# A change to a kernel

A Trainium2 kernel in Tile for eight cores. Each change is traced through the code before it is run; then its result is given, and at the end why.

## The inputs

From the reference program:

~~~python
kernel_name = 'mk_xattn_ffn_d1_seqx_r4_77a25b'
~~~

The reference program's inputs, by name, type and shape, before any split over the cores:

~~~text
x: bfloat16 [4, 1024, 256]
ctx_1024: bfloat16 [4, 154, 256]
L0_xattn_ln_m_g: bfloat16 [256]
L0_xattn_ln_m_b: bfloat16 [256]
L0_xattn_ln_l_g: bfloat16 [256]
L0_xattn_ln_l_b: bfloat16 [256]
L0_xattn_Wq: bfloat16 [256, 1024]
L0_xattn_Wkv: bfloat16 [256, 2048]
L0_xattn_Wout: bfloat16 [1024, 256]
L0_ffn_Wg: bfloat16 [256, 8]
L0_ffn_bg: bfloat16 [8]
L0_ffn_W1: bfloat16 [8, 256, 1024]
L0_ffn_b1: bfloat16 [8, 1024]
L0_ffn_W2: bfloat16 [8, 1024, 256]
L0_ffn_b2: bfloat16 [8, 256]
~~~

## The kernel

This version passes the check below.

~~~python
from concourse import mybir, bass
from concourse.replica_groups import get_cc_xor_peer_info
F32 = mybir.dt.float32
BF = mybir.dt.bfloat16
AF = mybir.ActivationFunctionType
ALU = mybir.AluOpType
AX = mybir.AxisListType
def input_shard_spec():
    return {
        "x": (("core_a", "core_b"), None, None),
        "ctx_1024": (("core_a", "core_b"), None, None),
        "L0_xattn_Wq": (None, "hbm"),
        "L0_xattn_Wout": ("hbm", None),
    }
def kernel(tc, ins, outs):
    nc = tc.nc
    out = outs[0][:, :, :].flatten_outer_dims()
    x, ctx = ins["x"], ins["ctx_1024"]
    KT_SIZES = [128] * 9 + [26]
    with (
        tc.sbuf_pool(name="const", bufs=1) as cp,
        tc.sbuf_pool(name="work", bufs=2) as wp,
        tc.sbuf_pool(name="pp", bufs=4) as ppool,
        tc.psum_pool(name="ps", bufs=2) as ps,
        tc.psum_pool(name="po", bufs=1) as po,
        tc.psum_pool(name="pg", bufs=2) as pg,
    ):
        pid = nc.sync.partition_id()
        h = pid % 2
        own0 = nc.sync.snap(h * 512)
        oth0 = nc.sync.snap(512 - h * 512)
        idn = cp.tile([128, 128], BF, name="idn")
        nc.gpsimd.memset(idn[:], 0.0)
        nc.gpsimd.affine_select(out=idn[:], in_=idn[:], pattern=[[-1, 128]], compare_op=ALU.not_equal, fill=1.0, base=0, channel_multiplier=1)
        xs = cp.tile([128, 8, 256], BF, name="xs")
        nc.sync.dma_start(out=xs[:, 0:4, :], in_=x[0, bass.ds(oth0, 512), :].rearrange("(t p) d -> p t d", p=128))
        nc.sync.dma_start(out=xs[:, 4:8, :], in_=x[0, bass.ds(own0, 512), :].rearrange("(t p) d -> p t d", p=128))
        cs = cp.tile([128, 2, 256], BF, name="cs")
        nc.scalar.dma_start(out=cs[:, 0, :], in_=ctx[0, 0:128, :])
        nc.scalar.dma_start(out=cs[0:26, 1, :], in_=ctx[0, 128:154, :])
        gb = cp.tile([128, 4, 2], BF, name="gb")
        for i, nm in enumerate(("ln_l_g", "ln_l_b", "ln_m_g", "ln_m_b")):
            nc.scalar.dma_start(out=gb[:, i, :], in_=ins["L0_xattn_" + nm].rearrange("(k p) -> p k", p=128))
        gbf = cp.tile([128, 4, 2], F32, name="gbf")
        nc.vector.tensor_copy(gbf[:], gb[:])
        wq = cp.tile([128, 2, 512], BF, name="wq")
        nc.scalar.dma_start(out=wq[:], in_=ins["L0_xattn_Wq"].rearrange("(k p) n -> p k n", p=128))
        wk = cp.tile([128, 2, 512], BF, name="wk")
        wv = cp.tile([128, 2, 512], BF, name="wv")
        wkv = ins["L0_xattn_Wkv"].rearrange("(k p) n -> p k n", p=128)
        nc.sync.dma_start(out=wk[:], in_=wkv[:, :, bass.ds(own0, 512)])
        nc.sync.dma_start(out=wv[:], in_=wkv[:, :, bass.ds(nc.sync.snap(own0 + 1024), 512)])
        wo = cp.tile([128, 4, 256], BF, name="wo")
        nc.sync.dma_start(out=wo[:], in_=ins["L0_xattn_Wout"].rearrange("(j p) n -> p j n", p=128))
        wg = cp.tile([128, 2, 8], BF, name="wg")
        nc.sync.dma_start(out=wg[:], in_=ins["L0_ffn_Wg"].rearrange("(k p) n -> p k n", p=128))
        bgr = cp.tile([1, 8], BF, name="bgr")
        nc.sync.dma_start(out=bgr[:], in_=ins["L0_ffn_bg"][None, :])
        b2 = cp.tile([8, 256], BF, name="b2")
        nc.sync.dma_start(out=b2[:], in_=ins["L0_ffn_b2"][:, :])
        b1 = cp.tile([128, 8, 8], BF, name="b1")
        nc.sync.dma_start(out=b1[:], in_=ins["L0_ffn_b1"].rearrange("e (c p) -> p e c", p=128))
        b1f = cp.tile([128, 8, 8], F32, name="b1f")
        w1 = cp.tile([128, 8, 2, 1024], BF, name="w1")
        w2 = cp.tile([128, 8, 8, 256], BF, name="w2")
        for e in range(8):
            nc.sync.dma_start(out=w1[:, e, :, :], in_=ins["L0_ffn_W1"][e].rearrange("(k p) n -> p k n", p=128))
            nc.sync.dma_start(out=w2[:, e, :, :], in_=ins["L0_ffn_W2"][e].rearrange("(k p) n -> p k n", p=128))
        nc.gpsimd.tensor_copy(b1f[:], b1[:])
        def stats(src, n, parts, nm):
            mv = cp.tile([128, n, 2], F32, name=nm)
            for t in range(n):
                p = parts[t]
                st = wp.tile([128, 6], F32, name="st")
                nc.vector.bn_stats(out=st[0:p, :], in_=src(t)[0:p])
                nc.vector.bn_aggr(out=mv[0:p, t, :], in_=st[0:p, :])
            return mv
        def rstd(mv, n, a, b, nm):
            sd = cp.tile([128, n], F32, name=nm + "s")
            r = cp.tile([128, n], F32, name=nm + "r")
            nc.vector.tensor_scalar(out=sd[:], in0=mv[:, :, 1], scalar1=a, scalar2=b, op0=ALU.mult, op1=ALU.add)
            nc.scalar.activation(sd[:], sd[:], AF.Sqrt)
            nc.vector.reciprocal(r[:], sd[:])
            return r
        EPS = 1e-5
        latT = cp.tile([128, 2, 1178], BF, name="latT")
        mvx = stats(lambda t: xs[:, t, :], 8, [128] * 8, "mvx")
        rx = rstd(mvx, 8, 1.0 + EPS, EPS * EPS, "rx")
        mvc = cp.tile([128, 2, 2], F32, name="mvc")
        nc.vector.memset(mvc[:], 1.0)
        for t, p in ((0, 128), (1, 26)):
            st = wp.tile([128, 6], F32, name="st")
            nc.vector.bn_stats(out=st[0:p, :], in_=cs[0:p, t, :])
            nc.vector.bn_aggr(out=mvc[0:p, t, :], in_=st[0:p, :])
        rc = rstd(mvc, 2, 1.0, EPS, "rc")
        xh = cp.tile([128, 8, 256], BF, name="xh")
        ch = cp.tile([128, 2, 256], BF, name="ch")
        for t in range(8):
            nc.vector.tensor_scalar(out=xh[:, t, :], in0=xs[:, t, :], scalar1=mvx[:, t, 0:1], scalar2=rx[:, t:t + 1], op0=ALU.subtract, op1=ALU.mult)
        for t, p in ((0, 128), (1, 26)):
            nc.vector.tensor_scalar(out=ch[0:p, t, :], in0=cs[0:p, t, :], scalar1=mvc[0:p, t, 0:1], scalar2=rc[0:p, t:t + 1], op0=ALU.subtract, op1=ALU.mult)
        for g in range(2):
            tp = pg.tile([128, 2, 512], BF, name="g")
            for k in range(2):
                for t in range(4):
                    nc.tensor.transpose(tp[:, k, t * 128:(t + 1) * 128], xh[:, g * 4 + t, k * 128:(k + 1) * 128], idn[:])
            for k in range(2):
                nc.vector.tensor_scalar(out=latT[:, k, g * 512:(g + 1) * 512], in0=tp[:, k, :], scalar1=gbf[:, 0, k:k + 1], scalar2=gbf[:, 1, k:k + 1], op0=ALU.mult, op1=ALU.add)
        tp = pg.tile([128, 2, 512], BF, name="g")
        for k in range(2):
            nc.tensor.transpose(tp[:, k, 0:128], ch[:, 0, k * 128:(k + 1) * 128], idn[:])
            nc.tensor.transpose(tp[:, k, 128:154], ch[0:26, 1, k * 128:(k + 1) * 128], idn[0:26, 0:26])
        for k in range(2):
            nc.vector.tensor_scalar(out=latT[:, k, 1024:1178], in0=tp[:, k, 0:154], scalar1=gbf[:, 2, k:k + 1], scalar2=gbf[:, 3, k:k + 1], op0=ALU.mult, op1=ALU.add)
        QT = [cp.tile([128, 1024], BF, name=f"QT{j}") for j in range(4)]
        KT = [cp.tile([128, 1178], BF, name=f"KT{j}") for j in range(4)]
        V = cp.tile([128, 10, 8, 65], BF, name="V")
        nc.gpsimd.memset(V[:, :, :, 64:65], 1.0)
        def proj(dst, w, j, c0, n):
            g = pg.tile([128, 512], F32, name="g")
            for k in range(2):
                nc.tensor.matmul(g[:, 0:n], w[:, k, j * 128:(j + 1) * 128], latT[:, k, c0:c0 + n], start=(k == 0), stop=(k == 1))
            nc.vector.tensor_copy(dst[:, c0:c0 + n], g[:, 0:n])
        def vproj(t):
            p = KT_SIZES[t]
            g = pg.tile([128, 512], F32, name="g")
            for k in range(2):
                nc.tensor.matmul(g[0:p, :], latT[:, k, t * 128:t * 128 + p], wv[:, k, :], start=(k == 0), stop=(k == 1))
            nc.vector.tensor_copy(V[0:p, t, :, 0:64], g[0:p, :].rearrange("p (a b) -> p a b", a=8))
        def kproj(j):
            proj(KT[j], wk, j, 0, 512)
            proj(KT[j], wk, j, 512, 512)
            proj(KT[j], wk, j, 1024, 154)
        kproj(0)
        proj(QT[0], wq, 0, 0, 512)
        OT = [cp.tile([128, 512], BF, name=f"OT{j}") for j in range(4)]
        def attn(b, j, mid):
            O = [po.tile([128, 4, 65], F32, name=f"O{i}") for i in range(2)]
            for t in range(10):
                p = KT_SIZES[t]
                S = ps.tile([128, 2, 512], F32, name="S")
                for i in range(2):
                    nc.tensor.matmul(S[0:p, i, :], KT[j][64 * i:64 * i + 64, t * 128:t * 128 + p], QT[j][64 * i:64 * i + 64, b * 512:(b + 1) * 512], start=True, stop=True)
                P = ppool.tile([128, 2, 512], BF, name="P")
                nc.scalar.activation(P[0:p], S[0:p], AF.Exp, scale=0.125)
                if b == 0 and j == 0:
                    vproj(t)
                for i in range(2):
                    for q in range(4):
                        nc.tensor.matmul(O[i][:, q, :], P[0:p, i, q * 128:(q + 1) * 128], V[0:p, t, 2 * j + i, :], start=(t == 0 and q == 0), stop=(t == 9 and q == 3), skip_group_check=True)
                if t in mid:
                    mid[t]()
            On = wp.tile([128, 4, 128], BF, name="On")
            for i in range(2):
                r = wp.tile([128, 4, 1], F32, name="rl")
                nc.vector.reciprocal(r[:], O[i][:, :, 64:65])
                nc.vector.tensor_tensor(On[:, :, i * 64:(i + 1) * 64], O[i][:, :, 0:64], r[:].to_broadcast([128, 4, 64]), op=ALU.mult)
            g = pg.tile([128, 512], BF, name="g")
            for q in range(4):
                nc.tensor.transpose(g[:, q * 128:(q + 1) * 128], On[:, q, :], idn[:])
            nc.vector.tensor_copy(OT[j][:], g[:])
        def wout(dst_fn):
            for hf in range(2):
                g = pg.tile([128, 2, 256], F32, name="g")
                for qq in range(2):
                    q = hf * 2 + qq
                    for j in range(4):
                        nc.tensor.matmul(g[:, qq, :], OT[j][:, q * 128:(q + 1) * 128], wo[:, j, :], start=(j == 0), stop=(j == 3))
                dst_fn(hf, g)
        send = cp.tile([128, 4, 256], BF, name="send")
        recv = cp.tile([128, 4, 256], BF, name="recv")
        for j in range(4):
            mid = {}
            if j < 3:
                mid[2] = lambda j=j: kproj(j + 1)
                mid[5] = lambda j=j: proj(QT[j + 1], wq, j + 1, 0, 512)
            attn(0, j, mid)
        wout(lambda hf, g: nc.vector.tensor_copy(send[:, hf * 2:hf * 2 + 2, :], g[:]))
        for j in range(4):
            proj(QT[j], wq, j, 512, 512)
        with tc.collective(replica_groups=[list(range(8))], shared_outs=[recv[:]], sems=1) as cc:
            for arm in tc.SwitchCoreId([mybir.EngineType.Pool]):
                to = get_cc_xor_peer_info(arm.logical, 1, node_id_4=arm.node_id_4)
                cc.remote_dma(recv[:], send[:], remote_sem=cc.sems[0], pid=to.peer_pid, routing_id=to.peer_routing_id, dma_engine_mask=to.peer_dma_mask)
                back = get_cc_xor_peer_info(arm.logical ^ 1, 1, node_id_4=arm.node_id_4)
                cc.wait_inc(cc.sems[0], back.peer_dma_mask.bit_count(), acquire=[recv[:]])
        for j in range(4):
            attn(1, j, {})
        x1 = cp.tile([128, 4, 256], F32, name="x1")
        xr = cp.tile([128, 4, 256], F32, name="xr")
        nc.gpsimd.tensor_tensor(xr[:], xs[:, 4:8, :], recv[:], op=ALU.add)
        wout(lambda hf, g: nc.vector.tensor_tensor(x1[:, hf * 2:hf * 2 + 2, :], g[:], xr[:, hf * 2:hf * 2 + 2, :], op=ALU.add))
        mv2 = stats(lambda t: x1[:, t, :], 4, [128] * 4, "mv2")
        r2 = rstd(mv2, 4, 1.0, EPS, "r2")
        xn = cp.tile([128, 4, 256], BF, name="xn")
        for t in range(4):
            nc.vector.tensor_scalar(out=xn[:, t, :], in0=x1[:, t, :], scalar1=mv2[:, t, 0:1], scalar2=r2[:, t:t + 1], op0=ALU.subtract, op1=ALU.mult)
        xnT = cp.tile([128, 2, 512], BF, name="xnT")
        for k in range(2):
            g = pg.tile([128, 512], BF, name="g")
            for t in range(4):
                nc.tensor.transpose(g[:, t * 128:(t + 1) * 128], xn[:, t, k * 128:(k + 1) * 128], idn[:])
            nc.vector.tensor_copy(xnT[:, k, :], g[:])
        ones = cp.tile([1, 128], BF, name="ones")
        nc.gpsimd.memset(ones[:], 1.0)
        lg = cp.tile([128, 4, 8], F32, name="lg")
        g = pg.tile([128, 4, 8], F32, name="g")
        for t in range(4):
            nc.tensor.matmul(g[:, t, :], ones[:], bgr[:], start=True, stop=False)
            for k in range(2):
                nc.tensor.matmul(g[:, t, :], xnT[:, k, t * 128:(t + 1) * 128], wg[:, k, :], start=False, stop=(k == 1))
        nc.vector.tensor_copy(lg[:], g[:])
        mx = cp.tile([128, 4, 1], F32, name="mx")
        nc.vector.reduce_max(mx[:], lg[:], axis=AX.X)
        nc.vector.tensor_tensor(lg[:], lg[:], mx[:].to_broadcast([128, 4, 8]), op=ALU.subtract)
        ex = cp.tile([128, 4, 8], F32, name="ex")
        nc.scalar.activation(ex[:], lg[:], AF.Exp)
        se = cp.tile([128, 4, 1], F32, name="se")
        nc.vector.reduce_sum(se[:], ex[:], axis=AX.X)
        wt = cp.tile([128, 4, 1], F32, name="wt")
        nc.vector.reciprocal(wt[:], se[:])
        pri = cp.tile([128, 4, 8], F32, name="pri")
        for e in range(8):
            nc.gpsimd.memset(pri[:, :, e:e + 1], float(8 - e))
        oh = cp.tile([128, 4, 8], F32, name="oh")
        nc.vector.tensor_scalar(out=oh[:], in0=lg[:], scalar1=0.0, scalar2=None, op0=ALU.is_ge)
        nc.vector.tensor_tensor(oh[:], oh[:], pri[:], op=ALU.mult)
        nc.vector.reduce_max(mx[:], oh[:], axis=AX.X)
        nc.vector.tensor_tensor(oh[:], oh[:], mx[:].to_broadcast([128, 4, 8]), op=ALU.is_equal)
        ohw = cp.tile([128, 4, 8], F32, name="ohw")
        nc.vector.tensor_tensor(ohw[:], oh[:], wt[:].to_broadcast([128, 4, 8]), op=ALU.mult)
        ohb = cp.tile([128, 4, 8], BF, name="ohb")
        nc.vector.tensor_copy(ohb[:], oh[:])
        g = pg.tile([8, 512], BF, name="g")
        for t in range(4):
            nc.tensor.transpose(g[0:8, t * 128:(t + 1) * 128], ohb[:, t, :], idn[:])
        ohT = cp.tile([8, 512], BF, name="ohT")
        nc.vector.tensor_copy(ohT[:], g[:])
        for hf in range(2):
            g = pg.tile([128, 2, 256], F32, name="g")
            for qq in range(2):
                q = hf * 2 + qq
                nc.tensor.matmul(g[:, qq, :], ohT[:, q * 128:(q + 1) * 128], b2[:], start=True, stop=True)
                nc.vector.scalar_tensor_tensor(out=x1[:, q, :], in0=g[:, qq, :], scalar=wt[:, q, :], in1=x1[:, q, :], op0=ALU.mult, op1=ALU.add)
        for e in range(8):
            hT = wp.tile([128, 8, 512], BF, name="hT")
            for c in range(8):
                g = pg.tile([128, 512], F32, name="g")
                for k in range(2):
                    nc.tensor.matmul(g[:], w1[:, e, k, c * 128:(c + 1) * 128], xnT[:, k, :], start=(k == 0), stop=(k == 1))
                nc.scalar.activation(hT[:, c, :], g[:], AF.Silu, bias=b1f[:, e, c:c + 1])
            for hf in range(2):
                y = ps.tile([128, 2, 256], F32, name="S")
                for qq in range(2):
                    q = hf * 2 + qq
                    for c in range(8):
                        nc.tensor.matmul(y[:, qq, :], hT[:, c, q * 128:(q + 1) * 128], w2[:, e, c, :], start=(c == 0), stop=(c == 7))
                    nc.vector.scalar_tensor_tensor(out=x1[:, q, :], in0=y[:, qq, :], scalar=ohw[:, q, e:e + 1], in1=x1[:, q, :], op0=ALU.mult, op1=ALU.add)
        fin = cp.tile([128, 4, 256], BF, name="fin")
        nc.vector.tensor_copy(fin[:], x1[:])
        allf = cp.tile([128, 8, 4, 256], BF, name="allf")
        with tc.collective(replica_groups=[list(range(8))], shared_outs=[allf[:]], sems=1, stream="gather") as cc:
            for arm in tc.SwitchCoreId([mybir.EngineType.Pool]):
                rank = arm.logical % 8
                if rank == 0:
                    cc.wait_entry_barrier(synchronizes=[allf[:]])
                    nc.gpsimd.tensor_copy(allf[:, 0], fin[:])
                    n = sum(get_cc_xor_peer_info(arm.logical + r, r, node_id_4=arm.node_id_4).peer_dma_mask.bit_count() for r in range(1, 8))
                    cc.wait_inc(cc.sems[0], n, acquire=[allf[:]])
                    for r in range(8):
                        nc.gpsimd.dma_start(out=out[r * 512:(r + 1) * 512, :].rearrange("(t p) d -> p t d", p=128), in_=allf[:, r])
                else:
                    to = get_cc_xor_peer_info(arm.logical, rank, node_id_4=arm.node_id_4)
                    cc.remote_dma(allf[:, rank], fin[:], remote_sem=cc.sems[0], pid=to.peer_pid, routing_id=to.peer_routing_id, dma_engine_mask=to.peer_dma_mask)
~~~

## The check

Each version is built for the chip and then run in the instruction-level simulator with its race detector on. The run must end, and the outputs must be finite and agree with the reference within bounds. A version can fail by a data race, a semaphore race, a deadlock, NaN or inf, wrong values, a read of memory that it has not written, or a refusal by the build. The simulator fills memory that was never written with NaN and refuses most reads of bytes that still belong to an earlier tile. Tile gives a tile its slot at its first write; tiles of one tag take their slots in the order in which the code first writes them, while other ready work may be reordered; a deadlock over slots is found when the kernel is built.

## Change 1, to the kernel above

~~~diff
--- before.py
+++ after.py
@@ -1,7 +1,9 @@
+from contextlib import ExitStack
 from concourse import mybir, bass
 from concourse.replica_groups import get_cc_xor_peer_info
 F32 = mybir.dt.float32
 BF = mybir.dt.bfloat16
+I32 = mybir.dt.int32
 AF = mybir.ActivationFunctionType
 ALU = mybir.AluOpType
 AX = mybir.AxisListType
@@ -20,11 +22,12 @@
     with (
         tc.sbuf_pool(name="const", bufs=1) as cp,
         tc.sbuf_pool(name="work", bufs=2) as wp,
-        tc.sbuf_pool(name="pp", bufs=4) as ppool,
-        tc.psum_pool(name="ps", bufs=2) as ps,
-        tc.psum_pool(name="po", bufs=1) as po,
-        tc.psum_pool(name="pg", bufs=2) as pg,
+        ExitStack() as att,
     ):
+        ppool = att.enter_context(tc.sbuf_pool(name="pp", bufs=4))
+        ps = att.enter_context(tc.psum_pool(name="ps", bufs=2))
+        po = att.enter_context(tc.psum_pool(name="po", bufs=1))
+        pg = att.enter_context(tc.psum_pool(name="pg", bufs=2))
         pid = nc.sync.partition_id()
         h = pid % 2
         own0 = nc.sync.snap(h * 512)
@@ -56,8 +59,9 @@
         nc.sync.dma_start(out=wg[:], in_=ins["L0_ffn_Wg"].rearrange("(k p) n -> p k n", p=128))
         bgr = cp.tile([1, 8], BF, name="bgr")
         nc.sync.dma_start(out=bgr[:], in_=ins["L0_ffn_bg"][None, :])
-        b2 = cp.tile([8, 256], BF, name="b2")
-        nc.sync.dma_start(out=b2[:], in_=ins["L0_ffn_b2"][:, :])
+        b2 = cp.tile([128, 8, 2], BF, name="b2")
+        nc.sync.dma_start(out=b2[:], in_=ins["L0_ffn_b2"].rearrange("e (c p) -> p e c", p=128))
+        b2f = cp.tile([128, 8, 2], F32, name="b2f")
         b1 = cp.tile([128, 8, 8], BF, name="b1")
         nc.sync.dma_start(out=b1[:], in_=ins["L0_ffn_b1"].rearrange("e (c p) -> p e c", p=128))
         b1f = cp.tile([128, 8, 8], F32, name="b1f")
@@ -67,6 +71,22 @@
             nc.sync.dma_start(out=w1[:, e, :, :], in_=ins["L0_ffn_W1"][e].rearrange("(k p) n -> p k n", p=128))
             nc.sync.dma_start(out=w2[:, e, :, :], in_=ins["L0_ffn_W2"][e].rearrange("(k p) n -> p k n", p=128))
         nc.gpsimd.tensor_copy(b1f[:], b1[:])
+        nc.gpsimd.tensor_copy(b2f[:], b2[:])
+        pri = cp.tile([128, 4, 8], F32, name="pri")
+        for e in range(8):
+            nc.gpsimd.memset(pri[:, :, e:e + 1], float(8 - e))
+        onb = cp.tile([128, 128], BF, name="onb")
+        nc.gpsimd.memset(onb[:], 1.0)
+        tri = cp.tile([128, 128], BF, name="tri")
+        nc.gpsimd.memset(tri[:], 1.0)
+        nc.gpsimd.affine_select(out=tri[:], in_=tri[:], pattern=[[1, 128]], compare_op=ALU.is_gt, fill=0.0, base=0, channel_multiplier=-1)
+        iof = cp.tile([128, 512], F32, name="iof")
+        nc.gpsimd.iota(iof[:], pattern=[[1, 512]], base=0, channel_multiplier=0, allow_small_or_imprecise_dtypes=True)
+        xsT = cp.tile([128, 2, 1024], BF, name="xsT")
+        nc.gpsimd.memset(xsT[:, :, 512:1024], 0.0)
+        ye = [cp.tile([128, 2, 512], BF, name=f"ye{i}") for i in range(2)]
+        for i in range(2):
+            nc.gpsimd.memset(ye[i][:], 0.0)
         def stats(src, n, parts, nm):
             mv = cp.tile([128, n, 2], F32, name=nm)
             for t in range(n):
@@ -219,43 +239,89 @@
         nc.vector.reduce_sum(se[:], ex[:], axis=AX.X)
         wt = cp.tile([128, 4, 1], F32, name="wt")
         nc.vector.reciprocal(wt[:], se[:])
-        pri = cp.tile([128, 4, 8], F32, name="pri")
-        for e in range(8):
-            nc.gpsimd.memset(pri[:, :, e:e + 1], float(8 - e))
         oh = cp.tile([128, 4, 8], F32, name="oh")
         nc.vector.tensor_scalar(out=oh[:], in0=lg[:], scalar1=0.0, scalar2=None, op0=ALU.is_ge)
         nc.vector.tensor_tensor(oh[:], oh[:], pri[:], op=ALU.mult)
         nc.vector.reduce_max(mx[:], oh[:], axis=AX.X)
-        nc.vector.tensor_tensor(oh[:], oh[:], mx[:].to_broadcast([128, 4, 8]), op=ALU.is_equal)
-        ohw = cp.tile([128, 4, 8], F32, name="ohw")
-        nc.vector.tensor_tensor(ohw[:], oh[:], wt[:].to_broadcast([128, 4, 8]), op=ALU.mult)
-        ohb = cp.tile([128, 4, 8], BF, name="ohb")
-        nc.vector.tensor_copy(ohb[:], oh[:])
-        g = pg.tile([8, 512], BF, name="g")
-        for t in range(4):
-            nc.tensor.transpose(g[0:8, t * 128:(t + 1) * 128], ohb[:, t, :], idn[:])
-        ohT = cp.tile([8, 512], BF, name="ohT")
-        nc.vector.tensor_copy(ohT[:], g[:])
+        ohl = cp.tile([128, 4, 2, 8], BF, name="ohl")
+        nc.vector.tensor_tensor(ohl[:, :, 0, :], pri[:], mx[:].to_broadcast([128, 4, 8]), op=ALU.is_equal)
+        nc.vector.tensor_tensor(ohl[:, :, 1, :], pri[:], mx[:].to_broadcast([128, 4, 8]), op=ALU.is_lt)
+        cnt = pg.tile([1, 16], F32, name="g")
+        for t in range(4):
+            nc.tensor.matmul(cnt[:], onb[:, 0:1], ohl[:, t, :, :].rearrange("p a b -> p (a b)"), start=(t == 0), stop=(t == 3))
+        cum = pg.tile([128, 4, 8], F32, name="g")
+        nc.tensor.matmul(cum[:], tri[:], ohl[:, :, 0, :], start=True, stop=False, skip_group_check=True)
+        for t in range(3):
+            for u in range(t + 1, 4):
+                nc.tensor.matmul(cum[:, u, :], onb[:], ohl[:, t, 0, :], start=False, stop=False, skip_group_check=True)
+        for t in range(4):
+            for u in range(4):
+                nc.tensor.matmul(cum[:, u, :], onb[:], ohl[:, t, 1, :], start=False, stop=(t == 3 and u == 3), skip_group_check=True)
+        ci = cp.tile([1, 16], I32, name="ci")
+        nc.vector.tensor_scalar(out=ci[:, 0:8], in0=cnt[:, 0:8], scalar1=1.0, scalar2=None, op0=ALU.max)
+        nc.vector.tensor_copy(ci[:, 8:16], cnt[:, 8:16])
+        PE, ACT, DVE = mybir.EngineType.PE, mybir.EngineType.Activation, mybir.EngineType.DVE
+        _, n_pe = nc.values_load_multi_w_load_instructions(ci[0:1, 0:8], engines=[PE], min_val=1, max_val=512)
+        _, n_act = nc.values_load_multi_w_load_instructions(ci[0:1, 0:8], engines=[ACT], min_val=1, max_val=512)
+        cs2 = cp.tile([128, 4, 8], F32, name="cs2")
+        nc.vector.tensor_tensor(cs2[:], ohl[:, :, 0, :], cum[:], op=ALU.mult)
+        pos = cp.tile([128, 4, 1], F32, name="pos")
+        nc.vector.reduce_sum(pos[:], cs2[:], axis=AX.X)
+        G = cp.tile([128, 4, 512], BF, name="G")
+        for t in range(4):
+            nc.vector.tensor_scalar(out=G[:, t, :], in0=iof[:], scalar1=pos[:, t, :], scalar2=None, op0=ALU.is_equal)
+        for k in range(2):
+            g = pg.tile([128, 512], F32, name="g")
+            for t in range(4):
+                nc.tensor.matmul(g[:], xn[:, t, k * 128:(k + 1) * 128], G[:, t, :], start=(t == 0), stop=(t == 3))
+            nc.vector.tensor_copy(xsT[:, k, 0:512], g[:])
+        _, n_dve = nc.values_load_multi_w_load_instructions(ci[0:1, 0:8], engines=[DVE], min_val=1, max_val=512)
+        _, s_dve = nc.values_load_multi_w_load_instructions(ci[0:1, 8:16], engines=[DVE], min_val=0, max_val=512)
+        att.close()
+        mp = att.enter_context(tc.sbuf_pool(name="mp", bufs=2))
+        hp = att.enter_context(tc.psum_pool(name="hp", bufs=4))
+        yp = att.enter_context(tc.psum_pool(name="yp", bufs=2))
+        yT = cp.tile([128, 2, 1024], BF, name="yT")
+        GT = cp.tile([128, 4, 512], BF, name="GT")
+        for e in range(8):
+            xe = mp.tile([128, 2, 512], BF, name="xe")
+            nc.vector.tensor_copy(xe[:], xsT[:, :, bass.ds(s_dve[e], 512)])
+            rp = nc.tensor.shape_register(e % 4)
+            nc.tensor.move_shape([rp], [[(1, n_pe[e])]])
+            ra = nc.scalar.shape_register(e % 4)
+            nc.scalar.move_shape([ra], [[(1, n_act[e])]])
+            rv = nc.vector.shape_register(e % 4)
+            nc.vector.move_shape([rv], [[(1, n_dve[e])]])
+            hT = mp.tile([128, 8, 512], BF, name="hT")
+            for c in range(8):
+                g = hp.tile([128, 512], F32, name="h")
+                for k in range(2):
+                    nc.tensor.matmul(g[:].shape_from_register(rp), w1[:, e, k, c * 128:(c + 1) * 128], xe[:, k, :].shape_from_register(rp), start=(k == 0), stop=(k == 1))
+                nc.scalar.activation(hT[:, c, :].shape_from_register(ra), g[:].shape_from_register(ra), AF.Silu, bias=b1f[:, e, c:c + 1])
+            for k in range(2):
+                y = yp.tile([128, 512], F32, name=f"y{k}")
+                for c in range(8):
+                    nc.tensor.matmul(y[:].shape_from_register(rp), w2[:, e, c, k * 128:(k + 1) * 128], hT[:, c, :].shape_from_register(rp), start=(c == 0), stop=(c == 7))
+                nc.vector.tensor_scalar(out=ye[e % 2][:, k, :].shape_from_register(rv), in0=y[:].shape_from_register(rv), scalar1=b2f[:, e, k:k + 1], scalar2=None, op0=ALU.add)
+            nc.vector.tensor_copy(yT[:, :, bass.ds(s_dve[e], 512)], ye[e % 2][:])
+            if e < 4:
+                g = hp.tile([128, 512], BF, name="h")
+                for t in range(4):
+                    nc.tensor.transpose(g[:, t * 128:(t + 1) * 128], G[:, t, e * 128:(e + 1) * 128], idn[:])
+                nc.vector.tensor_copy(GT[:, e, :], g[:])
+        ys = cp.tile([128, 4, 256], BF, name="ys")
         for hf in range(2):
-            g = pg.tile([128, 2, 256], F32, name="g")
-            for qq in range(2):
-                q = hf * 2 + qq
-                nc.tensor.matmul(g[:, qq, :], ohT[:, q * 128:(q + 1) * 128], b2[:], start=True, stop=True)
-                nc.vector.scalar_tensor_tensor(out=x1[:, q, :], in0=g[:, qq, :], scalar=wt[:, q, :], in1=x1[:, q, :], op0=ALU.mult, op1=ALU.add)
-        for e in range(8):
-            hT = wp.tile([128, 8, 512], BF, name="hT")
-            for c in range(8):
-                g = pg.tile([128, 512], F32, name="g")
+            g = hp.tile([128, 2, 2, 128], BF, name="h")
+            for q in range(2):
                 for k in range(2):
-                    nc.tensor.matmul(g[:], w1[:, e, k, c * 128:(c + 1) * 128], xnT[:, k, :], start=(k == 0), stop=(k == 1))
-                nc.scalar.activation(hT[:, c, :], g[:], AF.Silu, bias=b1f[:, e, c:c + 1])
-            for hf in range(2):
-                y = ps.tile([128, 2, 256], F32, name="S")
-                for qq in range(2):
-                    q = hf * 2 + qq
-                    for c in range(8):
-                        nc.tensor.matmul(y[:, qq, :], hT[:, c, q * 128:(q + 1) * 128], w2[:, e, c, :], start=(c == 0), stop=(c == 7))
-                    nc.vector.scalar_tensor_tensor(out=x1[:, q, :], in0=y[:, qq, :], scalar=ohw[:, q, e:e + 1], in1=x1[:, q, :], op0=ALU.mult, op1=ALU.add)
+                    c0 = (hf * 2 + q) * 128
+                    nc.tensor.transpose(g[:, q, k, :], yT[:, k, c0:c0 + 128], idn[:])
+            nc.vector.tensor_copy(ys[:, hf * 2:hf * 2 + 2, :], g[:].rearrange("p a b c -> p a (b c)"))
+        for t in range(4):
+            g = hp.tile([128, 256], F32, name="h")
+            for q in range(4):
+                nc.tensor.matmul(g[:], GT[:, q, t * 128:(t + 1) * 128], ys[:, q, :], start=(q == 0), stop=(q == 3))
+            nc.vector.scalar_tensor_tensor(out=x1[:, t, :], in0=g[:], scalar=wt[:, t, :], in1=x1[:, t, :], op0=ALU.mult, op1=ALU.add)
         fin = cp.tile([128, 4, 256], BF, name="fin")
         nc.vector.tensor_copy(fin[:], x1[:])
         allf = cp.tile([128, 8, 4, 256], BF, name="allf")
~~~

### Trace

1. Hunks in order.
 - Imports: `ExitStack`, `I32`.
 - Pools `pp`, `ps`, `po`, `pg` move into `att`.
 - `b2` becomes [128, 8, 2], with an F32 copy `b2f`.
 - New constants: `pri` (moved up), `onb`, `tri`, `iof`, the zeroed upper half of `xsT`, and zeroed `ye0`/`ye1`.
 - Routing: `ohb`, `ohT` and `ohw` go. `ohl`, `cnt`, `cum`, `ci`, register loads, `pos`, `G` and `xsT[0:512]` arrive.
 - `att.close()`, then pools `mp`, `hp`, `yp`.
 - Expert loop over register-length column runs into `yT`; `GT`, `ys`, and a final un-permute into `x1`.

2. Pools and PSUM. Before the close: `ps` holds 2 x 4 KiB = 4 banks, `po` O0 and O1 = 2, `pg` 2; total 8. After it: `hp` tag h, 4 banks; `yp` tags y0 and y1, 2 each, 4 banks; total 8. Do old names survive the close? After `att.close()` the code uses `mp`, `hp`, `yp`, `cp` only; the last `pg` tile is copied by `nc.vector.tensor_copy(xsT[:, k, 0:512], g[:])`. `ExitStack` may be entered again after `close()`.

3. SBUF bytes per partition, since about 24 KiB is new.
 - `w1` and `w2` 65536, `allf` 16384, `V` 10400, `KT` 9472, `QT` 8192, `latT` 4736: 114720.
 - Ten of 4096 (`xs`, `xsT`, both `ye`, `xh`, `OT`, `x1`, `xr`, `G`, `yT`, `GT`): 155680.
 - Eleven of 2048 (`wq`, `wk`, `wv`, `wo`, `iof`, `send`, `recv`, `xn`, `xnT`, `ys`, `fin`): 178208.
 - `cs` and `ch` 2048, small tiles about 3100: near 183400.
 - `wp`, now without `hT`: about 2200. `mp`: 2 x (2048 + 8192) = 20480, where the 8192 of `pp` was freed.
 - Total near 206000. The Trainium skill's SBUF page gives about 208 KiB usable, 212992. Nearly 7000 bytes remain.

4. Routing arithmetic. `oh` is (is max) x (8 - e), so `mx` = 8 - e* for the first maximal expert e*. `ohl[:, :, 0, :]` is `pri == mx`, the one-hot. `ohl[:, :, 1, :]` is `pri < mx`, true for e > e*. Summed over 512 tokens, column e of the second half counts tokens of experts below e, which is the start offset. `cnt[:, 0:8]` holds the counts and `cnt[:, 8:16]` the starts.

5. `tri`: the select keeps 1.0 where c - p > 0, otherwise fills 0. As lhsT, `tri` yields for token c the count over p < c: an exclusive rank. Does accumulation in `cum` lose anything? The first matmul, `start=True`, covers all 32 columns of the bank, so every later one adds. Pairs t < u add earlier blocks; the 16 matmuls on `ohl[:, t, 1, :]` add the starts to every block. No second start occurs in that bank. `cnt` is another `g` slot, thus another bank. Operands are 0 and 1 with fp32 sums up to 512: exact.

6. `cs2` multiplies the one-hot with `cum`, one PSUM input, as VectorE allows. `pos` is start + rank, a permutation of 0..511. `G[:, t, :]` compares `iof` 0..511 with `pos`. The gather `xn`(lhsT) x `G` gives [d, slot], each column one copied token, exact in bf16. Tokens map to slots correctly.

7. Slots of tag g: `cnt`, `cum`, then two gather tiles. The third use waits for the `ci` reads of `cnt`, the fourth for `cs2`; both precede and depend on nothing later. No cycle.

8. Registers. `ci[:, 0:8]` is max(count, 1), range 1..512; starts are 0..512. Both lie within the declared bounds. The loads read `ci` after VectorE wrote all 16 entries. The helper's internals are not printed, and neither is the capacity of the register files.

9. Expert loop, e = 0: s = 0, say n = 70. `xe` takes columns 0..511, all written. The matmul writes 70 columns of `h`; `start` at k = 0 and the add at k = 1 cover the same 70. `Silu` reads 70 and writes 70 of `hT[:, c, :]`; the y matmuls read 70. The tensor_scalar writes 70 columns of `ye[0]`. Is the full copy of `ye[0]` to `yT` a read of unwritten bytes? `nc.gpsimd.memset(ye[i][:], 0.0)` fills them.

10. Middle trip e = 3, s = 200: `yT[200:712]` is overwritten. Stale columns of `ye[1]` from e = 1 land beyond the run, and e = 4 at s + count replaces them. A zero count runs one column; the next expert has the same start and overwrites it. Last trip with count 0: s = 512, touching 512..1023 only, in bounds of 1024, and the xsT half there is zero. If expert 7 has tokens, its run ends at 511. Thus columns 0..511 end correct, provided the `yT` copies stay in order; they overlap and all run on VectorE, so Tile's write-after-write tracking keeps them.

11. Shape registers: `shape_register(e % 4)` is rewritten at e = 4 while e = 0 used it. Could the rewrite pass an older matmul? It would be wrong only if Tile ignored the register as a dependency. The instruction consumes it on the same engine queue. The Trainium skill does not say how Tile tracks this; the printed lines show no misorder, so this remains the main uncertainty.

12. Layout of the second GEMM: `w2[:, e, c, k*128:...]` as lhsT and `hT[:, c, :]` as rhs give [d, slot]. `b2f[:, e, k]` holds b2[e, k*128+p], matching partition d. The old code added wt * b2 and wt * y; the final line multiplies their sum by `wt[:, t, :]`. Equal apart from bf16 roundings of `ye`.

13. Un-permute: `GT[:, e, t*128...]` for e = 0..3 is the transpose of `G[:, t, e*128...]`, [slot, token]. All four blocks are written, one per trip. `ys[:, q, :]` is [slot, d] from transposes of `yT` columns c0 = (hf*2+q)*128. The product over q = 0..3 gives [token, d]. Bf16 transposes go to bf16 PSUM tiles of even dense runs.

14. Slots of `h`: per trip eight activations drain them, then one `GT` transpose; 4 buffers rotate. The `y` matmuls wait on `hT`, which waits on ScalarE draining `h`; no wait points back. `hT` bufs=2: trip 2 waits for trip 0's y matmuls, earlier in code. No loop.

15. Other neighbours: new memsets, select and iota on GpSimd touch SBUF only. `xnT`, `ones` and `bgr` are still used for the logits. No removed tile (`ohb`, `ohT`, `ohw`) is read later. The collectives keep their tiles and semaphores.

16. Forecast: no fault follows from the printed lines. The riskiest new access is the full-width copy of `ye` into `yT` at a runtime offset; the zero memset, together with later experts overwriting from s + count, closes it. What remains is the unprinted treatment of shape registers and register loads. The version should pass.

Verdict before the run: it passes the check (chance of passing: 73 in 100).

### Result

The version passed the check.

## Why change 1 passed

A near version read memory that it had not written, or went out of bounds:

~~~text
concourse.bass_interp.WorkerFailure: Worker process crashed during simulation: 1 (exit code 1), 2 (exit code 1), 3 (exit code 1), 4 (exit code 1), 5 (exit code 1), 6 (exit code 1), 7 (exit code 1), 8 (exit code 1)
Worker 1 raised RuntimeError: Attempt to read data for psum tensor y0_3035 (id: 157) accessed memory that's potentially conflicting with
- O0_2474 (line 157, id: 127)
(The other workers' errors are in this exception's `raised`, and on stderr.)
~~~

From that version to this one (the hunks that bear on the fault; 2 others are left out):

~~~diff
--- before.py
+++ after.py
@@ -81,10 +81,11 @@
         nc.gpsimd.memset(tri[:], 1.0)
         nc.gpsimd.affine_select(out=tri[:], in_=tri[:], pattern=[[1, 128]], compare_op=ALU.is_gt, fill=0.0, base=0, channel_multiplier=-1)
-        ioi = cp.tile([128, 512], I32, name="ioi")
-        nc.gpsimd.iota(ioi[:], pattern=[[1, 512]], base=0, channel_multiplier=0)
         iof = cp.tile([128, 512], F32, name="iof")
-        nc.gpsimd.tensor_copy(iof[:], ioi[:])
+        nc.gpsimd.iota(iof[:], pattern=[[1, 512]], base=0, channel_multiplier=0, allow_small_or_imprecise_dtypes=True)
         xsT = cp.tile([128, 2, 1024], BF, name="xsT")
         nc.gpsimd.memset(xsT[:, :, 512:1024], 0.0)
+        ye = [cp.tile([128, 2, 512], BF, name=f"ye{i}") for i in range(2)]
+        for i in range(2):
+            nc.gpsimd.memset(ye[i][:], 0.0)
         def stats(src, n, parts, nm):
             mv = cp.tile([128, n, 2], F32, name=nm)
@@ -275,6 +276,8 @@
                 nc.tensor.matmul(g[:], xn[:, t, k * 128:(k + 1) * 128], G[:, t, :], start=(t == 0), stop=(t == 3))
             nc.vector.tensor_copy(xsT[:, k, 0:512], g[:])
+        _, n_dve = nc.values_load_multi_w_load_instructions(ci[0:1, 0:8], engines=[DVE], min_val=1, max_val=512)
         _, s_dve = nc.values_load_multi_w_load_instructions(ci[0:1, 8:16], engines=[DVE], min_val=0, max_val=512)
         att.close()
+        mp = att.enter_context(tc.sbuf_pool(name="mp", bufs=2))
         hp = att.enter_context(tc.psum_pool(name="hp", bufs=4))
         yp = att.enter_context(tc.psum_pool(name="yp", bufs=2))
@@ -288,5 +291,7 @@
             ra = nc.scalar.shape_register(e % 4)
             nc.scalar.move_shape([ra], [[(1, n_act[e])]])
-            hT = wp.tile([128, 8, 512], BF, name="hT")
+            rv = nc.vector.shape_register(e % 4)
+            nc.vector.move_shape([rv], [[(1, n_dve[e])]])
+            hT = mp.tile([128, 8, 512], BF, name="hT")
             for c in range(8):
                 g = hp.tile([128, 512], F32, name="h")
@@ -298,5 +303,6 @@
                 for c in range(8):
                     nc.tensor.matmul(y[:].shape_from_register(rp), w2[:, e, c, k * 128:(k + 1) * 128], hT[:, c, :].shape_from_register(rp), start=(c == 0), stop=(c == 7))
-                nc.vector.tensor_scalar(out=yT[:, k, bass.ds(s_dve[e], 512)], in0=y[:], scalar1=b2f[:, e, k:k + 1], scalar2=None, op0=ALU.add)
+                nc.vector.tensor_scalar(out=ye[e % 2][:, k, :].shape_from_register(rv), in0=y[:].shape_from_register(rv), scalar1=b2f[:, e, k:k + 1], scalar2=None, op0=ALU.add)
+            nc.vector.tensor_copy(yT[:, :, bass.ds(s_dve[e], 512)], ye[e % 2][:])
             if e < 4:
                 g = hp.tile([128, 512], BF, name="h")
~~~

Every read of `g`, `hT` or `y` in the expert loop must stop at the columns that were written there. The `y` matmuls write through `shape_from_register(rp)`, so expert e fills only `n_pe[e]` of the 512 columns of `y`; the rest of that PSUM tile still holds what an earlier tile left.

The line that keeps it right is the read `in0=y[:].shape_from_register(rv)`, where `rv` carries `n_dve[e]`, loaded from the same `ci[0:1, 0:8]` as `n_pe`. The result goes into `ye[e % 2]`, which `nc.gpsimd.memset(ye[i][:], 0.0)` has filled, so the fixed 512-column copy into `yT` reads only written bytes. Stale columns of `ye` past the run are overwritten by later experts, or lie at column 512 and above, which `ys` does not read.

The near version read `in0=y[:]` at full width, straight into `yT`. Its message names `y0_3035` conflicting with `O0_2474`: after `att.close()` the `yp` tile lay over `po`'s former bytes, and the short matmul had not replaced them all. The rule that a read may not touch bytes still belonging to an earlier tile is the checker's, shown by the message. That the other differing lines are not needed for the pass was not run.

On a chip. No chip run of this version is shown, and a pass in the simulator leaves that open.

The trace in hindsight. The forecast was right, but its stated closing access was only half the risk. Step 9 follows the column counts through matmul, `Silu` and `ye`, and its memset question is sound. It says "The tensor_scalar writes 70 columns of `ye[0]`" and leaves out the matching read of `y` through `rv`, which the near version made at full width and failed on; step 16 names the `ye` copy instead.

Step 14 is false in "Per trip eight activations drain them, then one `GT` transpose": the transpose stands under `if e < 4`, so trips 4 to 7 have none. The slot conclusion is unaffected. Step 5 is loose in "all 32 columns of the bank": they are the 32 columns of `cum`, while a bank holds 512 fp32 columns; its conclusion stands, since every later matmul stays inside `cum`.

Steps 8 and 11 rested on the unprinted register helpers; the pass settles those doubts for the build and the simulator only. The space sum recounts to about 206000 bytes of about 208 KiB.

To carry over. When matmuls write a runtime number of columns into a reused PSUM slot, check that each reader of that tile is cut to the same count, and that any later fixed-width copy reads a buffer filled beforehand.
